# Completion semaphores for the attention weight loads in the front stage

A Trainium2 kernel in raw Bass, reviewed for correctness before it was run.

## The reference

~~~python
import numpy as np
import jax
import jax.numpy as jnp
def _softmax(x, axis=-1):
    return jax.nn.softmax(x, axis=axis)
def _gelu(x):
    return jax.nn.gelu(x, approximate=True)
def _silu(x):
    return jax.nn.silu(x)
def _sigmoid(x):
    return jax.nn.sigmoid(x)
def _layernorm(x, axis=-1, eps=1e-05):
    m = jnp.mean(x, axis=axis, keepdims=True)
    v = jnp.var(x, axis=axis, keepdims=True)
    return (x - m) / jnp.sqrt(v + eps)
def _scatter_add(tgt, idx, src, axis=0):
    return tgt.at[idx].add(src)
def _segment_sum(src, seg, n):
    return jax.ops.segment_sum(src, seg, n)
kernel_name = 'mk_prb_d1_jaxref_r4_de8ee5'
def setup_inputs(seed: int=0):
    np.random.seed(seed)
    _w = jnp.asarray
    def _L0_attn_setup():
        import jax, jax.numpy as jnp
        import numpy as np
        B, S, E, H, D = (1, 512, 256, 16, 64)
        LAM_INIT = 0.8
        LN_EPS = 1e-05
        key = jax.random.key(seed)
        ks = jax.random.split(key, 6)
        w = 0.02
        return {'X': jax.random.normal(ks[0], (B, S, E), dtype=jnp.float32), 'Wq': jax.random.normal(ks[1], (H, E, 2 * D), dtype=jnp.float32) * w, 'bq': jnp.zeros((H, 2 * D), dtype=jnp.float32), 'Wk': jax.random.normal(ks[2], (H, E, 2 * D), dtype=jnp.float32) * w, 'bk': jnp.zeros((H, 2 * D), dtype=jnp.float32), 'Wv': jax.random.normal(ks[3], (H, E, D), dtype=jnp.float32) * w, 'bv': jnp.zeros((H, D), dtype=jnp.float32), 'Wo': jax.random.normal(ks[4], (H * D, E), dtype=jnp.float32) * w, 'bo': jnp.zeros((E,), dtype=jnp.float32), 'gamma': jnp.ones((E,), dtype=jnp.float32), 'beta': jnp.zeros((E,), dtype=jnp.float32), 'lam': jnp.float32(0.5)}
    _L0_attn_in = _L0_attn_setup()
    def _L0_ffn_setup():
        import jax, jax.numpy as jnp
        import numpy as np
        B, S, D = (4, 512, 256)
        E, F = (8, 1024)
        key = jax.random.key(seed)
        ks = jax.random.split(key, 5)
        x = jax.random.normal(ks[0], (B, S, D), dtype=jnp.float32)
        switch_w = jax.random.normal(ks[1], (D, E), dtype=jnp.float32) * D ** (-0.5)
        switch_b = jnp.zeros((E,), dtype=jnp.float32)
        w1 = jax.random.normal(ks[2], (E, D, F), dtype=jnp.float32) * D ** (-0.5)
        b1 = jnp.zeros((E, F), dtype=jnp.float32)
        w2 = jax.random.normal(ks[3], (E, F, D), dtype=jnp.float32) * F ** (-0.5)
        b2 = jnp.zeros((E, D), dtype=jnp.float32)
        return {'x': x, 'switch_w': switch_w, 'switch_b': switch_b, 'w1': w1, 'b1': b1, 'w2': w2, 'b2': b2}
    _L0_ffn_in = _L0_ffn_setup()
    _d = {'L0_attn_X': _L0_attn_in['X'], 'L0_attn_Wq': _L0_attn_in['Wq'], 'L0_attn_bq': _L0_attn_in['bq'], 'L0_attn_Wk': _L0_attn_in['Wk'], 'L0_attn_bk': _L0_attn_in['bk'], 'L0_attn_Wv': _L0_attn_in['Wv'], 'L0_attn_bv': _L0_attn_in['bv'], 'L0_attn_Wo': _L0_attn_in['Wo'], 'L0_attn_bo': _L0_attn_in['bo'], 'L0_attn_gamma': _L0_attn_in['gamma'], 'L0_attn_beta': _L0_attn_in['beta'], 'L0_attn_lam': _L0_attn_in['lam'], 'L0_ffn_switch_w': _L0_ffn_in['switch_w'], 'L0_ffn_switch_b': _L0_ffn_in['switch_b'], 'L0_ffn_w1': _L0_ffn_in['w1'], 'L0_ffn_b1': _L0_ffn_in['b1'], 'L0_ffn_w2': _L0_ffn_in['w2'], 'L0_ffn_b2': _L0_ffn_in['b2']}
    _x0 = _d['L0_attn_X']
    _d['L0_attn_X'] = jax.random.normal(jax.random.fold_in(jax.random.key(seed), 1), (8, 512, 256), dtype=_x0.dtype)
    del _x0
    return _d
def reference(L0_attn_X, L0_attn_Wq, L0_attn_bq, L0_attn_Wk, L0_attn_bk, L0_attn_Wv, L0_attn_bv, L0_attn_Wo, L0_attn_bo, L0_attn_gamma, L0_attn_beta, L0_attn_lam, L0_ffn_switch_w, L0_ffn_switch_b, L0_ffn_w1, L0_ffn_b1, L0_ffn_w2, L0_ffn_b2):
    def _L0_attn_ref(X, Wq, bq, Wk, bk, Wv, bv, Wo, bo, gamma, beta, lam):
        import jax, jax.numpy as jnp
        import numpy as np
        B, S, E, H, D = (1, 512, 256, 16, 64)
        LAM_INIT = 0.8
        LN_EPS = 1e-05
        Q = jnp.einsum('bse,hec->bhsc', X, Wq) + bq[None, :, None, :]
        K = jnp.einsum('bse,hec->bhsc', X, Wk) + bk[None, :, None, :]
        V = jnp.einsum('bse,hed->bhsd', X, Wv) + bv[None, :, None, :]
        d = Wv.shape[-1]
        Q1, Q2 = (Q[..., :d], Q[..., d:])
        K1, K2 = (K[..., :d], K[..., d:])
        s = 1.0 / jnp.sqrt(jnp.float32(d))
        A1 = jnp.einsum('bhqd,bhkd->bhqk', Q1, K1) * s
        A2 = jnp.einsum('bhqd,bhkd->bhqk', Q2, K2) * s
        P = jax.nn.softmax(A1, axis=-1) - lam * jax.nn.softmax(A2, axis=-1)
        O = jnp.einsum('bhqk,bhkd->bhqd', P, V)
        Ocat = jnp.transpose(O, (0, 2, 1, 3)).reshape(O.shape[0], O.shape[2], -1)
        Y = Ocat @ Wo + bo
        mu = jnp.mean(Y, axis=-1, keepdims=True)
        var = jnp.var(Y, axis=-1, keepdims=True)
        Yn = (Y - mu) * jax.lax.rsqrt(var + LN_EPS) * gamma + beta
        return Yn * (1.0 - LAM_INIT)
    def _L0_ffn_ref(x, switch_w, switch_b, w1, b1, w2, b2):
        import jax, jax.numpy as jnp
        import numpy as np
        B, S, D = (4, 512, 256)
        E, F = (8, 1024)
        b, s, d = x.shape
        t = x.reshape(-1, d)
        logits = t @ switch_w + switch_b
        route_prob = jax.nn.softmax(logits, axis=-1)
        route_prob_max = jnp.max(route_prob, axis=-1)
        routes = jnp.argmax(route_prob, axis=-1)
        out = jnp.zeros_like(t)
        n_experts = w1.shape[0]
        for e in range(n_experts):
            h = jax.nn.gelu(t @ w1[e] + b1[e])
            y = h @ w2[e] + b2[e]
            mask = (routes == e)[:, None]
            out = jnp.where(mask, y, out)
        out = out * route_prob_max[:, None]
        return out.reshape(b, s, d)
    x = L0_attn_X
    xn = _layernorm(x, axis=-1)
    x = x + _L0_attn_ref(xn, L0_attn_Wq, L0_attn_bq, L0_attn_Wk, L0_attn_bk, L0_attn_Wv, L0_attn_bv, L0_attn_Wo, L0_attn_bo, L0_attn_gamma, L0_attn_beta, L0_attn_lam) + _L0_ffn_ref(xn, L0_ffn_switch_w, L0_ffn_switch_b, L0_ffn_w1, L0_ffn_b1, L0_ffn_w2, L0_ffn_b2)
    return x
_drawn_inputs = setup_inputs
def setup_inputs(seed=0):
    import zlib
    import numpy as np
    out = dict(_drawn_inputs(seed))
    spreads = {'L0_attn_bq': (0.0, 0.8),
     'L0_attn_bk': (0.0, 2.0),
     'L0_attn_bv': (0.0, 0.8),
     'L0_attn_bo': (0.0, 0.432),
     'L0_attn_gamma': (1.0, 0.2),
     'L0_attn_beta': (0.0, 0.464),
     'L0_ffn_switch_b': (0.0, 0.1),
     'L0_ffn_b1': (0.0, 0.309),
     'L0_ffn_b2': (0.0, 0.1)}
    factors = {'L0_attn_Wq': 8.0, 'L0_attn_Wk': 8.0, 'L0_attn_Wv': 5.894}
    for name, (base, spread) in spreads.items():
        noise = np.random.default_rng([zlib.crc32(name.encode()), seed]).standard_normal(out[name].shape)
        drawn = base * np.exp(spread * noise) if base else spread * noise
        out[name] = jnp.asarray(drawn.astype(out[name].dtype))
    for name, factor in factors.items():
        out[name] = (out[name] * factor).astype(out[name].dtype)
    return out
~~~

## The kernel before

This version failed with a semaphore race:

~~~text
SemaphoreRace: SP (I-67) increments semaphore 128:w_raw from 16 to 32 and is not ordered after Activation (I-3056)'s wait for it >= 16, which can be met by SP (I-55) (incremented it to 16) and also by this update: on hardware the wait may pass after either.
~~~

Parts that the change does not touch are left out, as marked.

~~~python
from contextlib import ExitStack
import concourse.bass as bass
from concourse import mybir
F32 = mybir.dt.float32
F32R = mybir.dt.float32r
I32 = mybir.dt.int32
U32 = mybir.dt.uint32
ALU = mybir.AluOpType
ACT = mybir.ActivationFunctionType
AXX = mybir.AxisListType.X
P = 128
B, S, E = 8, 512, 256
H, D = 16, 64
T = B * S
NT = T // P
KT = E // P
EPS = 1e-5
SCALE = float(D) ** -0.5
OUT_SCALE = 1.0 - 0.8
NE, F = 8, 1024
FT = F // P
FFN_TILE = 256
FFN_TILES = (T + NE * (FFN_TILE - 1)) // FFN_TILE
SLOTS = FFN_TILES * FFN_TILE
FS = FFN_TILE // P
MAXT = T // FFN_TILE
PAIRS = H // 2
QT = S // P
TPP = 2 * QT
ITERS = B * PAIRS // 2
WQK = KT * 2 * 2 * P
WPAIR = WQK + KT * 2 * D
C_ID, C_UP, C_J, C_T = 0, P, 2 * P, 2 * P + MAXT
C_TOKEN = C_T + FFN_TILES
CONSTS = C_TOKEN + NT
MOMENT_STEPS, RECIPROCAL_STEP = 9, 5
# ... lines 37 to 48 left out
    dve.wait_ge(s_root, roots)
    step(v.tensor_tensor(dif, root, root, ALU.mult))
    step(v.tensor_tensor(dif, dif, ve, ALU.mult))
    step(v.tensor_scalar(dif, dif, -0.5, 1.5, ALU.mult, ALU.add))
    step(v.tensor_tensor(rstd, root, dif, ALU.mult))
GROUP = 2 * P
GROUPS = T // GROUP
TURNS = ((0, 2), (2, 9), (9, 16))
ACT_GROUPS = 13
EX = 3
FIRST_V = 4
ROUTE_OPS = (2, 1, 3, 3, 0, 0, 0, 3, 3, 3, 2, 2, 2, 1)
FIRST_SHIFT = MOMENT_STEPS + 1
def front_stage(nc, ins, wp_d, xn_d, token_d, oT_d, consts, slot_u, prob, tile_expert):
    with ExitStack() as ctx:
        def sb(name, shape, dt=F32):
            return ctx.enter_context(nc.sbuf_tensor(name, shape, dt))
        def ps(name, shape):
            return ctx.enter_context(nc.psum_tensor(name, shape, F32))
        def sem(name):
            return ctx.enter_context(nc.semaphore(name))
        def then(first, second):
            with ExitStack() as early:
                was = [early.enter_context(nc.sbuf_tensor(*x)) for x in first]
            return was, [ctx.enter_context(nc.sbuf_tensor(*x)) for x in second]
        (xT,), (xl,) = then([("xT", [P, KT, T], F32)], [("xl", [P, KT, T], F32R)])
        xh = [sb(f"xh{b}", [P, KT, S], F32R) for b in range(2)]
        w = [sb(f"w{j}", [P, 2, WQK], F32R) for j in range(2)]
        wv = [sb(f"wv{a}", [P, 2, KT, 2, P], F32R) for a in range(2)]
        bias = sb("bias", [P, PAIRS, 4])
        bias_of = {"q": 0, "k": 2}
        bv = sb("bv", [P, PAIRS * P])
        lam = sb("lam", [P, 1])
        parts = {"q": [sb(f"q_parts{u}", [P, 2, S], F32R) for u in range(2)],
                 "k": [sb(f"k_parts{u}", [P, 2, S], F32R) for u in range(2)]}
        qs = [[sb(f"qs{j}{u}", [P, 2, S], F32R) for u in range(2)] for j in range(2)]
        ks = [[sb(f"ks{j}{u}", [P, 2, 2, S], F32R) for u in range(2)] for j in range(2)]
        v = [sb(f"v{a}", [P, QT, 2 * P]) for a in range(2)]
        raw = sb("raw0", [P, WPAIR])
        raws, (ex,) = then([(f"raw{p}", [P, WPAIR], F32) for p in (1, 2)], [("e", [P, EX, 2, S], F32)])
        raws = {0: raw, 1: raws[0], 2: raws[1]}
        pm = sb("pm", [P, 4, S])
        (xin,), pTs = then([("xin", [P, NT, E], F32)],
                           [(f"pT{j}{u}", [P, QT, S], F32) for j in range(2) for u in range(2)])
        pT = [pTs[0:2], pTs[2:4]]
        tne = [P, NT, NE]
        counts = [2 * (b - a) for a, b in TURNS]
        route, oT = then([("lg", tne, F32), ("ex_r", tne, F32), ("oh", tne, F32), ("inc", [P, NE, NT], F32),
                          ("exc", [P, NE, NT], F32), ("ones", [P, P], F32), ("col", [P, NT], F32),
                          ("den", [P, NT], F32)]
                         + [(f"stats{i}", [P, c, 6], F32) for i, c in enumerate(counts)]
                         + [(f"mom{i}", [P, 7, c], F32) for i, c in enumerate(counts)],
                         [(f"oT{j}", [P, 2, S], F32R) for j in range(2)])
        lg, exr, oh, inc, exc, ones, col, den = route[:8]
        stats, mom = route[8:8 + len(TURNS)], route[8 + len(TURNS):]
        flat = exr[:, :, :].rearrange("p t e -> p (t e)")
        more = flat[:, 0:NE * MAXT].rearrange("p (e j) -> p e j", j=MAXT)
        past = flat[:, 0:FFN_TILES * NE].rearrange("p (n e) -> p n e", e=NE)
        nmax = sb("nmax", [P, 2, 2])
        rsum, rrec, coef = sb("rsum", [P, 4, 2]), sb("rrec", [P, 4, 2]), sb("coef", [P, 4, 1])
        sw, swb, weight = sb("sw", [P, KT, NE]), sb("swb", [P, NE]), sb("weight", [P, NE])
        tiles, tile_end, base = sb("tiles", [P, NE]), sb("tile_end", [P, NE]), sb("base", [P, NE])
        te_f, no_token = sb("te_f", [P, FFN_TILES]), sb("no_token", [P, SLOTS // P])
        p_score = [ps(f"p_score{a}", [P, 2, S]) for a in range(2)]
        p_tr, p_pv = ps("p_tr", [P, QT, P]), ps("p_pv", [P, S])
        p_proj = [ps(f"p_proj{a}", [P, S]) for a in range(2)]
        pX = [p_score[a // 2][:, a % 2, :].rearrange("p (k s) -> p k s", s=GROUP) for a in range(4)]
        pL = p_pv[:, 0:NT * NE].rearrange("p (t e) -> p t e", e=NE)
        pC, pR = pL, p_pv[:, NT * NE:2 * NT * NE].rearrange("p (t e) -> p t e", e=NE)
        s_const, s_sw, s_bias = sem("n_const"), sem("n_sw"), sem("n_bias")
        s_x = [sem(f"n_x{n}") for n in range(GROUPS)]
        s_xst, s_stat, s_m, s_root, s_xn = sem("n_xst"), sem("n_stat"), sem("n_mom"), sem("n_root"), sem("n_xn")
        s_xnd = sem("n_xnd")
        s_xtr, s_xT, s_logit = sem("n_xtr"), sem("n_xT"), sem("n_logit")
        s_raw, s_wvhi, s_wvlo = sem("w_raw"), sem("w_vhi"), sem("w_vlo")
        s_wqs = sem("w_qs")
        s_wqhi, s_wqlo, s_wst = sem("w_qhi"), sem("w_qlo"), [sem(f"w_st{j}") for j in range(2)]
        s_ones, s_zero, s_zeroed = sem("r_ones"), sem("r_zero"), sem("r_zeroed")
        s_rd, s_re, s_rank, s_route = sem("r_dve"), sem("r_exp"), sem("r_rank"), sem("r_route")
        s_w, s_wv = [sem(f"a_w{j}") for j in range(2)], [sem(f"a_wv{a}") for a in range(2)]
        s_dup = [[sem(f"a_dup{j}{u}") for u in range(2)] for j in range(2)]
        s_xhi, s_xlo = sem("a_xhi"), sem("a_xlo")
        s_proj, s_hi, s_lo, s_vp, s_v = sem("a_proj"), sem("a_hi"), sem("a_lo"), sem("a_vp"), sem("a_v")
        s_score, s_max, s_exp = sem("a_score"), sem("a_max"), sem("a_exp")
        s_rec, s_coef, s_e1, s_comb = sem("a_rec"), sem("a_coef"), sem("a_e1"), sem("a_comb")
        s_tr, s_pT, s_pv, s_ohi, s_olo = sem("a_tr"), sem("a_pT"), sem("a_pv"), sem("a_ohi"), sem("a_olo")
        s_ost = [sem(f"a_ost{j}") for j in range(2)]
        s_scat, s_lam, s_bq = sem("a_scat"), sem("a_lam"), sem("a_bq")
        ident = consts[:, C_ID:C_ID + P]
        upper = consts[:, C_UP:C_UP + P]
        LAG = 4
        DUPS = 8
        NPAIRS = 2 * ITERS
        STEPS = NPAIRS * TPP
        QUARTERS = T // P
        SHIFTED, ONEHOT = 3, 9
        RANK_STEP = 6
        ORDER = ("q0", "k0", "q1", "k1")
        AT_STEP = {0: "q0", 1: "k0", 2: "q1", 3: "k1"}
        V_STEP = 6
        PV_STEP = {5: (0, 1), 7: (2, 3)}
        def batch_of(pair):
            return pair // PAIRS
        def weights(j, part, what, u, k):
            o = (0 if what == "q" else KT * 2 * P) + k * 2 * P + u * P
            return w[j][:, part, o:o + P]
        def x_part(batch, part, k, a, b):
            if part == 0:
                return xh[batch % 2][:, k, a:b]
            return xl[:, k, batch * S + a:batch * S + b]
        def raw_of(pair):
            return raws.get(pair, raw)
        def wv_of(pair, part):
            return wv[pair // 2 % 2][:, part, :, pair % 2, :]
        x_v = ins["x"].rearrange("(n s p) e -> n p s e", s=2, p=P)
        xn_v = xn_d.rearrange("(n s p) e -> n p s e", s=2, p=P)
        HALF = KT * 2 * P
        block = ctx.enter_context(nc.Block())
        @block.sync
        def _(sp):
            def load_x(n):
                sp.dma_start(xin[:, 2 * n:2 * n + 2, :], x_v[n]).then_inc(s_x[n], 16)
            def load_raw(pair):
                sp.dma_start(raw_of(pair)[:, :], ins["w_attn"][pair]).then_inc(s_raw, 16)
            def store_xn(n):
                sp.wait_ge(s_xn, 2 * n + 2)
                sp.dma_start(xn_v[n], xin[:, 2 * n:2 * n + 2, :]).then_inc(s_xst, 16)
            def store_w(pair):
                j = pair % 2
                sp.wait_ge(s_wvlo, pair + 1)
                sp.dma_start(wp_d[pair, :, :, WQK:WPAIR].rearrange("p a (k d) -> p a k d", d=P),
                             wv[pair // 2 % 2][:, :, :, j, :].bitcast(F32)).then_inc(s_wst[j], 16)
                sp.wait_ge(s_wqlo, 2 * pair + 2)
                sp.dma_start(wp_d[pair, :, :, 0:WQK], w[j][:, :, :].bitcast(F32)).then_inc(s_wst[j], 16)
            def load_w(pair):
                j = pair % 2
                sp.wait_ge(s_proj, 4 * (pair - 2) + 4)
                sp.dma_start(w[j][:, :, :].bitcast(F32), wp_d[pair % PAIRS, :, :, 0:WQK]).then_inc(s_w[j], 16)
            def load_wv(it):
                a = it % 2
                sp.wait_ge(s_vp, 2 * (it - 2) + 2)
                for c in range(2):
                    sp.dma_start(wv[a][:, :, :, c, :].bitcast(F32),
                                 wp_d[(2 * it + c) % PAIRS, :, :, WQK:WPAIR].rearrange("p a (k d) -> p a k d", d=P)
                                 ).then_inc(s_wv[a], 16)
            def spread(u, what, pair):
                j = pair % 2
                n = 4 * pair + 2 * u + (what == "k")
                sp.wait_ge(s_lo, n + 1)
                src = parts[what][u]
                for m in range(2):
                    a = src[m * D:(m + 1) * D]
                    if what == "q":
                        for part in range(2):
                            sp.dma_start(qs[j][u][part * D:(part + 1) * D, m, :].bitcast(F32),
                                         a[:, part, :].bitcast(F32)).then_inc(s_dup[j][u], 16)
                    else:
                        for half in range(2):
                            sp.dma_start(ks[j][u][half * D:(half + 1) * D, m, :, :].bitcast(F32),
                                         a[:, :, :].bitcast(F32)).then_inc(s_dup[j][u], 16)
            def store_o(pair):
                j, batch = pair % 2, batch_of(pair)
                sp.wait_ge(s_olo, pair + 1)
                sp.dma_start(oT_d[pair % PAIRS, :, :, batch * S:(batch + 1) * S], oT[j][:, :, :].bitcast(F32)
                             ).then_inc(s_ost[j], 16)
            load_x(0)
            load_x(1)
            sp.dma_start(consts[:, :], ins["consts"]).then_inc(s_const, 16)
            load_raw(0)
            for n in range(2, 5):
                load_x(n)
            sp.dma_start(sw[:, :, :], ins["sw"]).then_inc(s_sw, 16)
            sp.dma_start(bias[:, :, :], ins["attn_bias"]).then_inc(s_bias, 16)
            sp.dma_start(lam[:, :], ins["lam"]).then_inc(s_bias, 16)
            sp.dma_start(swb[:, :], ins["swb"]).then_inc(s_bias, 16)
            for n in range(5, 9):
                load_x(n)
            load_raw(1)
            for n in range(9, GROUPS):
                load_x(n)
            load_raw(2)
            sp.dma_start(bv[:, :], ins["bv"]).then_inc(s_bias, 16)
            for n in range(2):
                store_xn(n)
            sp.wait_ge(s_zero, 1)
            sp.dma_start(token_d.rearrange("(p n) a -> p (n a)", p=P), no_token[:, :]).then_inc(s_zeroed, 16)
            for n in range(2, 5):
                store_xn(n)
            for u in range(2):
                for what in "qk":
                    spread(u, what, 0)
            sp.wait_ge(s_wvlo, 1)
            sp.wait_ge(s_wqlo, 2)
            load_raw(3)
            for n in range(5, GROUPS):
                store_xn(n)
            for pair in range(3):
                store_w(pair)
# ... lines 247 to 260 left out
                        for what in "qk":
                            spread(u, what, pair + 1)
                if pair >= 2:
                    store_o(pair - 2)
            store_o(NPAIRS - 2)
            store_o(NPAIRS - 1)
            for j in range(2):
                sp.wait_ge(s_ost[j], 16 * ITERS)
        @block.gpsimd
        def _(pool):
            def split_x(quarter):
                batch, c = quarter // QT, quarter % QT * P
                hi, x = xh[batch % 2][:, :, c:c + P], xT[:, :, quarter * P:(quarter + 1) * P]
                if batch >= 2 and quarter % QT == 0:
                    pool.wait_ge(s_proj, 4 * PAIRS * (batch - 1))
                    pool.wait_ge(s_vp, PAIRS * (batch - 1))
                nc.gpsimd.tensor_copy(hi, x).then_inc(s_xhi, 1)
                pool.wait_ge(s_xhi, quarter - QT + 2)
                nc.gpsimd.tensor_tensor(xl[:, :, quarter * P:(quarter + 1) * P], x, hi.bitcast(F32), ALU.subtract
                                        ).then_inc(s_xlo, 1)
            def low_v(pair):
                pool.wait_ge(s_wvhi, pair + 1)
                src = raw_of(pair)[:, WQK:WPAIR].rearrange("p (k d) -> p k d", d=P)
                nc.gpsimd.tensor_tensor(wv_of(pair, 1), src, wv_of(pair, 0).bitcast(F32), ALU.subtract
                                        ).then_inc(s_wvlo, 1)
            def low_qk(pair, half):
                pool.wait_ge(s_wqhi, 2 * pair + half + 1)
                a, b = half * HALF, (half + 1) * HALF
                nc.gpsimd.tensor_tensor(w[pair % 2][:, 1, a:b], raw_of(pair)[:, a:b],
                                        w[pair % 2][:, 0, a:b].bitcast(F32), ALU.subtract).then_inc(s_wqlo, 1)
            nc.gpsimd.memset(ones[:, :], 1.0).then_inc(s_ones, 1)
            for e in range(NE):
                last_op = nc.gpsimd.memset(weight[:, e:e + 1], float(NE - e))
            last_op.then_inc(s_ones, 1)
            nc.gpsimd.memset(no_token[:, :], 0.0).then_inc(s_zero, 1)
            low_v(0)
            low_qk(0, 0)
            low_qk(0, 1)
            pool.wait_ge(s_xhi, 1)
            nc.gpsimd.tensor_tensor(xl[:, :, 0:S], xT[:, :, 0:S], xh[0][:, :, :].bitcast(F32), ALU.subtract
                                    ).then_inc(s_xlo, 1)
            low_v(1)
            low_qk(1, 0)
            low_qk(1, 1)
            low_v(2)
            low_qk(2, 0)
            low_qk(2, 1)
            for g in range(STEPS):
                pair, st = g // TPP, g % TPP
                it, t = g // (2 * TPP), g % (2 * TPP)
                pool.wait_ge(s_rec, g + 1)
                e1 = ex[:, g % EX, 0, :]
                nc.gpsimd.tensor_tensor(e1, e1, rrec[:, g % 4, 0:1].to_broadcast([P, S]), ALU.mult
                                        ).then_inc(s_e1, 1)
                if pair + 3 < PAIRS:
                    if st == 2:
                        low_v(pair + 3)
                    if st == 4:
                        low_qk(pair + 3, 0)
                    if st == 5:
                        low_qk(pair + 3, 1)
                if t == 0 and it + QT < QUARTERS:
                    split_x(it + QT)
                if t in (6, 14) and 1 <= it <= NT // 2:
                    c = 2 * (it - 1) + (t == 14)
                    if c == 0:
                        pool.wait_ge(s_route, 1)
                        pool.wait_ge(s_zeroed, 16)
                    pool.indirect_dma_start(
                        out=token_d, out_offset=bass.IndirectOffsetOnAxis(ap=slot_u[:, c:c + 1], axis=0),
                        in_=consts[:, C_TOKEN + c:C_TOKEN + c + 1], in_offset=None).then_inc(s_scat, 16)
            pool.wait_ge(s_scat, 16 * NT)
        @block.scalar
        def _(act):
            def high_v(pair):
                if pair >= 4:
                    act.wait_ge(s_wst[pair % 2], 32 * ((pair - 4) // 2 + 1))
                    act.wait_ge(s_vp, 2 * (pair // 2 - 2) + 2)
                act.wait_ge(s_raw, 16 * (pair + 1))
                src = raw_of(pair)[:, WQK:WPAIR].rearrange("p (k d) -> p k d", d=P)
                nc.scalar.copy(wv_of(pair, 0), src).then_inc(s_wvhi, 1)
            def scale_q(pair):
                wq = raw_of(pair)[:, 0:HALF]
                nc.scalar.activation(wq, wq, ACT.Identity, scale=SCALE).then_inc(s_wqs, 1)
            def high_qk(pair, half):
                a, b = half * HALF, (half + 1) * HALF
                if half == 0:
                    act.wait_ge(s_wqs, pair + 1)
                    if pair >= 2:
                        act.wait_ge(s_proj, 4 * (pair - 2) + 4)
                        act.wait_ge(s_wst[pair % 2], 32 * (pair // 2))
                nc.scalar.copy(w[pair % 2][:, 0, a:b], raw_of(pair)[:, a:b]).then_inc(s_wqhi, 1)
            def root(i):
                act.wait_ge(s_m, FIRST_SHIFT * i + RECIPROCAL_STEP)
                nc.scalar.activation(mom[i][:, 5, :], mom[i][:, 4, :], ACT.Sqrt).then_inc(s_root, 1)
            def normalise(i, n):
                if n == TURNS[i][0]:
                    act.wait_ge(s_m, FIRST_SHIFT * (i + 1))
                for s in range(2):
                    c = 2 * (n - TURNS[i][0]) + s
                    tile = xin[:, 2 * n + s, :]
                    nc.scalar.activation(tile, tile, ACT.Identity, bias=mom[i][:, 6, c:c + 1],
                                         scale=mom[i][:, 1, c:c + 1]).then_inc(s_xn, 1)
            def evacuate(n):
                act.wait_ge(s_xtr, n + 1)
                nc.scalar.copy(xT[:, :, n * GROUP:(n + 1) * GROUP], pX[n % 4]).then_inc(s_xT, 1)
            def high_part(pair, what):
                n = 4 * pair + ORDER.index(what)
                u, j = int(what[1]), pair % 2
                act.wait_ge(s_proj, n + 1)
                if pair >= 1:
                    act.wait_ge(s_dup[1 - j][u], 16 * DUPS * ((pair - 1) // 2 + 1))
                if n == 0:
                    act.wait_ge(s_bq, 1)
                b = bias[:, pair % PAIRS, bias_of[what[0]] + u:bias_of[what[0]] + u + 1]
                nc.scalar.activation(parts[what[0]][u][:, 0, :], p_proj[n % 2][:, :],
                                     ACT.Identity, bias=b).then_inc(s_hi, 1)
            def copy_pT(g):
                pair, st = g // TPP, g % TPP
                act.wait_ge(s_tr, g + 1)
                if g == 0:
                    act.wait_ge(s_xst, 16 * GROUPS)
                if st == 0 and pair >= 2:
                    act.wait_ge(s_pv, pair - 1)
                qt = st % QT
                nc.scalar.copy(pT[pair % 2][st // QT][:, :, qt * P:(qt + 1) * P], p_tr[:, :, :]).then_inc(s_pT, 1)
            def copy_o(pair):
                act.wait_ge(s_pv, pair + 1)
                if pair == 0:
                    act.wait_ge(s_route, 1)
                if pair >= 2:
                    act.wait_ge(s_ost[pair % 2], 16 * (pair // 2))
                nc.scalar.copy(oT[pair % 2][:, 0, :], p_pv[:, :]).then_inc(s_ohi, 1)
            act.wait_ge(s_raw, 16)
            scale_q(0)
            high_v(0)
            high_qk(0, 0)
            high_qk(0, 1)
            root(0)
            normalise(0, 0)
            normalise(0, 1)
            evacuate(0)
            evacuate(1)
            act.wait_ge(s_logit, 2)
            nc.scalar.copy(xh[0][:, :, :], xT[:, :, 0:S]).then_inc(s_xhi, 1)
            act.wait_ge(s_raw, 32)
            scale_q(1)
            high_v(1)
            high_qk(1, 0)
            high_qk(1, 1)
            root(1)
            normalise(1, 2)
            high_part(0, "q0")
            high_part(0, "k0")
            for n in range(3, 9):
                normalise(1, n)
                evacuate(n - 1)
                if n == 5:
                    high_part(0, "q1")
                if n == 6:
                    high_part(0, "k1")
            evacuate(8)
            act.wait_ge(s_raw, 48)
            scale_q(2)
            high_v(2)
            high_qk(2, 0)
            high_qk(2, 1)
            root(2)
            normalise(2, 9)
            for n in range(10, GROUPS):
                if n < ACT_GROUPS:
                    normalise(2, n)
                evacuate(n - 1)
            evacuate(GROUPS - 1)
            for g in range(STEPS):
                pair, st = g // TPP, g % TPP
                if st == 0 and pair >= 2:
                    copy_o(pair - 2)
                what = AT_STEP.get(st - 1)
                if what and pair + 1 < NPAIRS:
                    high_part(pair + 1, what)
                if g >= LAG:
                    copy_pT(g - LAG)
                for m in range(2):
                    act.wait_ge(s_max, g + 1)
                    if m == 0:
                        if g == 0:
                            act.wait_ge(s_wvlo, 3)
                            act.wait_ge(s_wqlo, 6)
                        if g >= EX:
                            act.wait_ge(s_comb, g - EX + 1)
                    nc.scalar.activation(ex[:, g % EX, m, :], p_score[g % 2][:, m, :], ACT.Exp,
                                         bias=nmax[:, g % 2, m:m + 1],
                                         accum_out=rsum[:, g % 4, m:m + 1]).then_inc(s_exp, 1)
                if g == 1:
                    act.wait_ge(s_rd, SHIFTED)
                    nc.scalar.activation(exr[:, :, :], lg[:, :, :], ACT.Exp).then_inc(s_re, 1)
                if pair + 3 < PAIRS:
                    if st == 1:
                        act.wait_ge(s_raw, 16 * (pair + 4))
                        high_v(pair + 3)
                    if st == 2:
                        scale_q(pair + 3)
                    if st == 3:
                        high_qk(pair + 3, 0)
                    if st == 4:
                        high_qk(pair + 3, 1)
            for g in range(STEPS - LAG, STEPS):
                copy_pT(g)
            copy_o(NPAIRS - 2)
            copy_o(NPAIRS - 1)
        @block.vector
        def _(dve):
            vec = nc.vector
            def shift_and_scale(i):
                a, b = TURNS[i]
                for n in range(a, b):
                    dve.wait_ge(s_x[n], 16)
                    for s in range(2):
                        vec.bn_stats(stats[i][:, 2 * (n - a) + s, :], xin[:, 2 * n + s, :]).then_inc(s_stat, 1)
                dve.wait_ge(s_stat, 2 * b)
                done = [0]
                def step(ins_):
                    done[0] += 1
                    ins_.then_inc(s_m, 1)
                    dve.wait_ge(s_m, FIRST_SHIFT * i + done[0])
                moments(nc, dve, step, stats[i], mom[i], s_root, i + 1)
                step(vec.scalar_tensor_tensor(out=mom[i][:, 6, :], in0=mom[i][:, 0, :], scalar=-1.0,
                                              in1=mom[i][:, 1, :], op0=ALU.mult, op1=ALU.mult))
            def normalise(n):
                for s in range(2):
                    c = 2 * (n - TURNS[2][0]) + s
                    tile = xin[:, 2 * n + s, :]
                    vec.tensor_scalar(tile, tile, mom[2][:, 0, c:c + 1], mom[2][:, 1, c:c + 1],
                                      ALU.subtract, ALU.mult).then_inc(s_xnd, 1)
            def routing():
                done = [0]
                def step(ins_):
                    done[0] += 1
                    ins_.then_inc(s_rd, 1)
                def ready():
                    dve.wait_ge(s_rd, done[0])
                dve.wait_ge(s_bias, 64)
                dve.wait_ge(s_logit, NT // 2)
                step(vec.tensor_tensor(lg[:, :, :], pL, swb[:, :].unsqueeze(1).to_broadcast(tne), ALU.add))
                yield
                ready()
                step(vec.tensor_reduce(col[:, :], lg[:, :, :], AXX, ALU.max))
                yield
                ready()
                step(vec.tensor_tensor(lg[:, :, :], lg[:, :, :], col[:, :].unsqueeze(2).to_broadcast(tne),
                                       ALU.subtract))
                yield
                ready()
                dve.wait_ge(s_re, 1)
                step(vec.tensor_reduce(den[:, :], exr[:, :, :], AXX, ALU.add))
                yield
                ready()
                step(vec.reciprocal(prob[:, :], den[:, :]))
                yield
                step(vec.tensor_scalar(oh[:, :, :], lg[:, :, :], 0.0, None, ALU.is_equal))
                yield
                ready()
                dve.wait_ge(s_ones, 2)
                step(vec.tensor_tensor(exr[:, :, :], oh[:, :, :], weight[:, :].unsqueeze(1).to_broadcast(tne),
                                       ALU.mult))
                yield
                ready()
                step(vec.tensor_reduce(col[:, :], exr[:, :, :], AXX, ALU.max))
                yield
                ready()
                step(vec.tensor_tensor(oh[:, :, :], exr[:, :, :], col[:, :].unsqueeze(2).to_broadcast(tne),
                                       ALU.is_equal))
                yield
# ... lines 535 to 638 left out
            for g in range(STEPS):
# ... lines 640 to 655 left out
                if st == 1 and pair >= 2:
                    low_o(pair - 2)
                for _ in range(ROUTE_OPS[g] if g < len(ROUTE_OPS) else 0):
                    next(route_on)
            assert next(route_on, "over") == "over"
# ... lines 661 to 668 left out
        def _(pe):
            def transpose_x(n):
                if n >= ACT_GROUPS:
                    pe.wait_ge(s_xnd, 2 * (n - ACT_GROUPS) + 2)
                else:
                    pe.wait_ge(s_xn, 2 * n + 2)
                if n >= 4:
# ... lines 676 to 694 left out
            def project(pair, what):
# ... lines 696 to 705 left out
                if what == "q0":
                    if pair < PAIRS:
                        pe.wait_ge(s_wqlo, 2 * pair + 2)
                    else:
                        pe.wait_ge(s_w[j], 16 * ((pair - PAIRS) // 2 + 1))
                    pe.wait_ge(s_xlo, QT * batch + 1)
# ... lines 712 to 716 left out
            def values(n, projected):
# ... lines 718 to 722 left out
                if half == 0:
                    if it < QT:
                        pe.wait_ge(s_wvlo, 2 * it + 2)
                    else:
                        pe.wait_ge(s_wv[it % 2], 32 * ((it - QT) // 2 + 1))
                    pe.wait_ge(s_xlo, QT * batch + 1)
# ... lines 729 to 813 left out
def ffn_and_output_stage(nc, ins, xn_d, token_d, ys_d, oT_d, consts, tile_expert, slot_u, prob, out):
    with ExitStack() as ctx:
        def sb(name, shape, dt=F32):
            return ctx.enter_context(nc.sbuf_tensor(name, shape, dt))
        def ps(name, shape):
            return ctx.enter_context(nc.psum_tensor(name, shape, F32))
        def sem(name):
            return ctx.enter_context(nc.semaphore(name))
        HG = FT // 2
        SC = SLOTS // P
        assert SC <= P
        G, R, GROUPS = 2 * P, 4, T // (2 * P)
        OPS = 3
        o_shape = [P, 2, PAIRS, G]
        def then(first, second):
            with ExitStack() as early:
                was = [early.enter_context(nc.sbuf_tensor(*x)) for x in first]
            return was, [ctx.enter_context(nc.sbuf_tensor(*x)) for x in second]
# ... lines 832 to 875 left out
        THREE = ((0, 0), (0, 1), (1, 0))
        LOOPED = FFN_TILES - 1
        assert LOOPED % 2 == 0 and LOOPED >= 6
        class Turn:
            def __init__(self, n, j, half, exact):
                self.n, self.j, self.half, self.exact = n, j, half, exact
                self.half_next = half + 1 if j == 1 else half
                self.half_before = half - 1 if j == 0 else half
            def after(self, k):
                return self.n >= k if self.exact else True
            def has(self, k):
                return self.n + k < FFN_TILES if self.exact else True
        def turns(body, before_last=None, after_third=None):
            def run(engine):
# ... lines 890 to 903 left out
        def _(sp):
# ... lines 905 to 907 left out
            def load(dst, j, name, e, signal):
                src = ins[name][bass.ds(e, 1)]
                if len(dst.shape) == 3:
                    sp.dma_start(dst[:, :, :], src.rearrange("a p k f -> (a p) k f")).then_inc(signal[j], 16)
                else:
                    sp.dma_start(dst[:, :], src.rearrange("a p f -> (a p) f")).then_inc(signal[j], 16)
            e = expert(0)
# ... lines 915 to 939 left out
            def store(n, j):
                sp.wait_ge(s_yb, n + 1)
                sp.dma_start(ys_v[bass.ds(n, 1)].rearrange("a p s e -> (a p) s e"), y[j][:, :, :]
                             ).then_inc(s_st[j], 16)
            sp.dma_start(wo[:, :, :], ins["wo"]).then_inc(s_wo, 16)
            sp.dma_start(rows[:, :, :], ins["out_rows"]).then_inc(s_rows_in, 16)
            x_v = ins["x"].rearrange("(n s p) e -> n p s e", s=2, p=P)
            out_v = out.rearrange("(n s p) e -> n p s e", s=2, p=P)
            oT_v = oT_d.rearrange("h p c t -> p c h t")
# ... lines 949 to 1069 left out
        def _(dve):
# ... lines 1071 to 1099 left out
            def body(t):
                n, j = t.n, t.j
                for g in range(HG):
# ... lines 1103 to 1107 left out
                    if t.has(1):
                        if g < KT:
                            w1_high(n + 1, 1 - j, t.half_next, g, not t.after(1))
                        else:
                            w1_low(n + 1, 1 - j, g - KT)
                if t.has(1):
# ... lines 1114 to 1238 left out
def build(nc, ins, out):
    wp_d = nc.dram_tensor("weight_parts_scratch", [PAIRS, P, 2, WPAIR], F32).ap()
    xn_d = nc.dram_tensor("xn_scratch", [T, E], F32).ap()
    token_d = nc.dram_tensor("token_scratch", [SLOTS, 1], F32).ap()
    ys_d = nc.dram_tensor("ys_scratch", [SLOTS, E], F32).ap()
    oT_d = nc.dram_tensor("oT_scratch", [PAIRS, P, 2, T], F32).ap()
    with ExitStack() as ctx:
        def sb(name, shape, dt=F32):
            return ctx.enter_context(nc.sbuf_tensor(name, shape, dt))
        consts = sb("consts", [P, CONSTS])
        slot_u, prob = sb("slot_u", [P, NT], U32), sb("prob", [P, NT])
        tile_expert = sb("tile_expert", [P, FFN_TILES], I32)
        front_stage(nc, ins, wp_d, xn_d, token_d, oT_d, consts, slot_u, prob, tile_expert)
        ffn_and_output_stage(nc, ins, xn_d, token_d, ys_d, oT_d, consts, tile_expert, slot_u, prob, out)
def kernel(L0_attn_X, L0_attn_Wq, L0_attn_bq, L0_attn_Wk, L0_attn_bk, L0_attn_Wv, L0_attn_bv, L0_attn_Wo,
           L0_attn_bo, L0_attn_gamma, L0_attn_beta, L0_attn_lam, L0_ffn_switch_w, L0_ffn_switch_b,
# ... lines 1255 to 1271 left out
    arrays = {
# ... lines 1273 to 1275 left out
        "swb": wide(L0_ffn_switch_b),
        "w_attn": np.concatenate([by_pair(L0_attn_Wq, 2 * D), by_pair(L0_attn_Wk, 2 * D),
                                  by_pair(L0_attn_Wv, D)], axis=2),
        "attn_bias": np.concatenate([a(L0_attn_bq).T.reshape(P, PAIRS, 2), a(L0_attn_bk).T.reshape(P, PAIRS, 2)],
# ... lines 1280 to 1291 left out
    ins = {k: nc.dram_tensor("in_" + k, x.shape, F32, kind="ExternalInput").ap() for k, x in arrays.items()}
    out = nc.dram_tensor("out", [T, E], F32, kind="ExternalOutput").ap()
    build(nc, ins, out)
    r = run_bass_kernel_spmd(nc, [{"in_" + k: x for k, x in arrays.items()}], core_ids=[0])
    return r.results[0]["out"].reshape(B, S, E)
~~~

## The change

The front stage stages each head pair's raw attention weights in SBUF: pairs 0, 1 and 2 have buffers of their own and later pairs reuse the first. The change gives each raw buffer its own completion semaphore, so loads in flight together no longer count on one. A helper `loaded(pair)` computes the threshold for a pair, and `high_v` and `scale_q` call it where the data is first read. The separate waits before those calls are removed.

~~~diff
--- before.py
+++ after.py
@@ -119,9 +119,9 @@
         s_x = [sem(f"n_x{n}") for n in range(GROUPS)]
         s_xst, s_stat, s_m, s_root, s_xn = sem("n_xst"), sem("n_stat"), sem("n_mom"), sem("n_root"), sem("n_xn")
         s_xnd = sem("n_xnd")
         s_xtr, s_xT, s_logit = sem("n_xtr"), sem("n_xT"), sem("n_logit")
-        s_raw, s_wvhi, s_wvlo = sem("w_raw"), sem("w_vhi"), sem("w_vlo")
+        s_raw, s_wvhi, s_wvlo = [sem(f"w_raw{a}") for a in range(3)], sem("w_vhi"), sem("w_vlo")
         s_wqs = sem("w_qs")
         s_wqhi, s_wqlo, s_wst = sem("w_qhi"), sem("w_qlo"), [sem(f"w_st{j}") for j in range(2)]
         s_ones, s_zero, s_zeroed = sem("r_ones"), sem("r_zero"), sem("r_zeroed")
         s_rd, s_re, s_rank, s_route = sem("r_dve"), sem("r_exp"), sem("r_rank"), sem("r_route")
@@ -168,9 +168,9 @@
         def _(sp):
             def load_x(n):
                 sp.dma_start(xin[:, 2 * n:2 * n + 2, :], x_v[n]).then_inc(s_x[n], 16)
             def load_raw(pair):
-                sp.dma_start(raw_of(pair)[:, :], ins["w_attn"][pair]).then_inc(s_raw, 16)
+                sp.dma_start(raw_of(pair)[:, :], ins["w_attn"][pair]).then_inc(s_raw[pair if pair < 3 else 0], 16)
             def store_xn(n):
                 sp.wait_ge(s_xn, 2 * n + 2)
                 sp.dma_start(xn_v[n], xin[:, 2 * n:2 * n + 2, :]).then_inc(s_xst, 16)
             def store_w(pair):
@@ -331,16 +331,19 @@
                         in_=consts[:, C_TOKEN + c:C_TOKEN + c + 1], in_offset=None).then_inc(s_scat, 16)
             pool.wait_ge(s_scat, 16 * NT)
         @block.scalar
         def _(act):
+            def loaded(pair):
+                act.wait_ge(s_raw[pair if pair < 3 else 0], 16 if pair < 3 else 16 * (pair - 1))
             def high_v(pair):
                 if pair >= 4:
                     act.wait_ge(s_wst[pair % 2], 32 * ((pair - 4) // 2 + 1))
                     act.wait_ge(s_vp, 2 * (pair // 2 - 2) + 2)
-                act.wait_ge(s_raw, 16 * (pair + 1))
+                loaded(pair)
                 src = raw_of(pair)[:, WQK:WPAIR].rearrange("p (k d) -> p k d", d=P)
                 nc.scalar.copy(wv_of(pair, 0), src).then_inc(s_wvhi, 1)
             def scale_q(pair):
+                loaded(pair)
                 wq = raw_of(pair)[:, 0:HALF]
                 nc.scalar.activation(wq, wq, ACT.Identity, scale=SCALE).then_inc(s_wqs, 1)
             def high_qk(pair, half):
                 a, b = half * HALF, (half + 1) * HALF
@@ -390,9 +393,8 @@
                     act.wait_ge(s_route, 1)
                 if pair >= 2:
                     act.wait_ge(s_ost[pair % 2], 16 * (pair // 2))
                 nc.scalar.copy(oT[pair % 2][:, 0, :], p_pv[:, :]).then_inc(s_ohi, 1)
-            act.wait_ge(s_raw, 16)
             scale_q(0)
             high_v(0)
             high_qk(0, 0)
             high_qk(0, 1)
@@ -402,9 +404,8 @@
             evacuate(0)
             evacuate(1)
             act.wait_ge(s_logit, 2)
             nc.scalar.copy(xh[0][:, :, :], xT[:, :, 0:S]).then_inc(s_xhi, 1)
-            act.wait_ge(s_raw, 32)
             scale_q(1)
             high_v(1)
             high_qk(1, 0)
             high_qk(1, 1)
@@ -419,9 +420,8 @@
                     high_part(0, "q1")
                 if n == 6:
                     high_part(0, "k1")
             evacuate(8)
-            act.wait_ge(s_raw, 48)
             scale_q(2)
             high_v(2)
             high_qk(2, 0)
             high_qk(2, 1)
@@ -456,9 +456,8 @@
                     act.wait_ge(s_rd, SHIFTED)
                     nc.scalar.activation(exr[:, :, :], lg[:, :, :], ACT.Exp).then_inc(s_re, 1)
                 if pair + 3 < PAIRS:
                     if st == 1:
-                        act.wait_ge(s_raw, 16 * (pair + 4))
                         high_v(pair + 3)
                     if st == 2:
                         scale_q(pair + 3)
                     if st == 3:
~~~

## The check

The check is the build for the chip, then a run in the instruction-level simulator with its race detector on. The run must end, and the outputs must be finite and agree with the reference within bounds. The ways it can end:

A. it passes
B. a data race: two accesses to the same memory (SBUF, PSUM or DRAM) that nothing orders, a PSUM bank conflict among them
C. a semaphore race: a wait that different increments can meet, or an increment or clear that is not ordered with a wait and can change what the wait sees
D. deadlock or hang: instructions wait on each other for ever, whether the build finds the cycle, the simulator stops, or the run times out
E. NaN or inf turns up in an output or on the way
F. wrong values: finite, but they differ from the reference by more than the check allows
G. a read of memory that was never written or still holds another tile's data, or an access out of bounds
H. the build refuses the kernel: no space, an operand or instruction that the hardware rules do not allow, or a check of the builder such as low-precision accumulation
I. the chip stops the program with an error

## The review, before the run

**Changed counts.** `raw_of` maps pairs 0, 1 and 2 to three buffers and pairs 3 and up back to `raw`. `s_raw[0]` therefore counts pair 0 (16), pair 3 (32), pair 4 (48) and so on. `loaded` waits for `16 * (pair - 1)`, which gives 32 for pair 3 and 48 for pair 4. The numbers match. `s_raw[1]` and `s_raw[2]` get one load each and are waited on at 16.

**Next increment of `s_raw[0]`.** `load_raw(3)` follows `sp.wait_ge(s_wvlo, 1)` and `sp.wait_ge(s_wqlo, 2)`. Pool raises these only after ScalarE's `high_v(0)` and both `high_qk(0, …)`, which follow ScalarE's waits at 16. The update is ordered after those waits, and the overwrite of `raw` after its last readers. The reported race is closed. The Trainium skill's DMA page asks for one semaphore per in-flight buffer, and these loads now have that.

**Safe on inspection.**
- `scale_q` writes in place and `high_qk` waits on `s_wqs`.
- `ex` overlays raw1 and raw2, but ScalarE waits `s_wvlo` 3 and `s_wqlo` 6 before the first exp.
- Each `s_x[n]` has one DMA.
- The `xh[0]` copy is ordered behind `s_logit`.
- The front stage now has 77 semaphores by count, starting near number 100, which stays within 256.

**Least trusted place: SP's program order against ScalarE's.** The previous run stopped near the first ScalarE wait, so nothing later had been exercised.

ScalarE, after `evacuate(8)`, runs `scale_q(2)`, `high_v(2)` and `high_qk(2, 0)`, and only then `root(2)` and `normalise(2, 9)`. For pair 2, `high_qk` executes `act.wait_ge(s_wst[pair % 2], 32 * (pair // 2))`, which is `s_wst[0] >= 32`. Only `store_w` raises that semaphore, so both DMAs of `store_w(0)` must finish first.

SP issues `store_w(0)` in `for pair in range(3): store_w(pair)`. That loop stands after `for n in range(5, GROUPS): store_xn(n)`. `store_xn(9)` waits for `s_xn >= 20`. When ScalarE reaches `high_qk(2, 0)` it has normalised groups 0 to 8, which is 18 increments. The next two come from `normalise(2, 9)`, behind the blocked wait.

The cycle is closed:
- ScalarE `high_qk(2, 0)` needs SP `store_w(0)`.
- SP `store_w(0)` is behind SP `store_xn(9)`.
- `store_xn(9)` needs ScalarE `normalise(2, 9)`, which is behind `high_qk(2, 0)`.

VectorE cannot break the cycle. Its `normalise` raises `s_xnd` and needs `mom[2]`, whose square root is `root(2)`, also behind the blocked wait.

**A second stall on the same path.** `store_xn` waits `s_xn >= 2 * n + 2` for every group. ScalarE normalises only groups below `ACT_GROUPS = 13`, for a total of 26. `store_xn(13)` wants 28. Groups 13 to 15 signal `s_xnd`, which `transpose_x` uses and `store_xn` does not.

**A later semaphore race, not reached.** The first DMA of `store_w(2)` waits only for `s_wvlo >= 3`. It can raise `s_wst[0]` before ScalarE's wait at 32, because that wait stands after `high_v(2)`. With 16 from pair 0 and 16 from pair 2 the wait could pass too early. SP must first pass `store_xn(9)`, so the hang comes first.

**What could come earlier.** The VectorE lines that prepare `bias` and `lam` are not shown. A partial wait on `s_bias`, which counts four DMAs, would be a race before the hang. The visible wait is the full 64.

A 2%, B 4%, C 7%, D 83%, E 0.5%, F 1.5%, G 1%, H 0.5%, I 0.5%

Forecast: D

## The result

The version deadlocked.

~~~text
DeadlockException: Deadlock detected!
simulate(): machine quiescent with 41 timeline(s) still parked — deadlock:
  core 0 I-100: parked on SemWait { wait: SyncWait { sync_type: semaphore, id: 157, ant_name: Some("a_lo"), wait_mode: sem_ge_imm, wait_value: Some(3), wait_reg: None }, receive_overhead_ns: 0 }
  core 0 I-14072: parked on SemWait { wait: SyncWait { sync_type: semaphore, id: 123, ant_name: Some("n_xn"), wait_mode: sem_ge_imm, wait_value: Some(20), wait_reg: None }, receive_overhead_ns: 12 }
  core 0 I-1801: parked on SemWait { wait: SyncWait { sync_type: semaphore, id: 134, ant_name: Some("w_qhi"), wait_mode: sem_ge_imm, wait_value: Some(5), wait_reg: None }, receive_overhead_ns: 35 }
  core 0 I-1803: parked on DeviceAcquire { device: Engine { engine: Pool, component: WAIT_STAGE }, role: OTHER, parts: DeviceParts { mask: 65535, mode: 0 } }
  core 0 I-1805: parked on DeviceAcquire { device: Engine { engine: Pool, component: WAIT_STAGE }, role: OTHER, parts: DeviceParts { mask: 65535, mode: 0 } }
  core 0 I-1806: parked on DeviceAcquire { device: Engine { engine: Pool, component: WAIT_STAGE }, role: OTHER, parts: DeviceParts { mask: 65535, mode: 0 } }
  core 0 I-1808: parked on DeviceAcquire { device: Engine { engine: Pool, component: WAIT_STAGE }, role: OTHER, parts: DeviceParts { mask: 65535, mode: 0 } }
  core 0 I-1810: parked on DeviceAcquire { device: Engine { engine: Pool, component: WAIT_STAGE }, role: OTHER, parts: DeviceParts { mask: 65535, mode: 0 } }
  core 0 I-1812: parked on DeviceAcquire { device: Engine { engine: Pool, component: WAIT_STAGE }, role: OTHER, parts: DeviceParts { mask: 65535, mode: 0 } }
  core 0 I-1814: parked on DeviceAcquire { device: Engine { engine: Pool, component: WAIT_STAGE }, role: OTHER, parts: DeviceParts { mask: 65535, mode: 0 } }
  core 0 I-1816: parked on DeviceAcquire { device: Engine { engine: Pool, component: WAIT_STAGE }, role: OTHER, parts: DeviceParts { mask: 65535, mode: 0 } }
  core 0 I-1824: parked on DeviceAcquire { device: Engine { engine: Pool, component: ISSUE_QUEUE }, role: OTHER, parts: DeviceParts { mask: 65535, mode: 0 } }
  core 0 I-3129: parked on SemWait { wait: SyncWait { sync_type: semaphore, id: 136, ant_name: Some("w_st0"), wait_mode: sem_ge_imm, wait_value: Some(32), wait_reg: None }, receive_overhead_ns: 8 }
  core 0 I-3130: parked on DeviceAcquire { device: Engine { engine: Activation, component: WAIT_STAGE }, role: OTHER, parts: DeviceParts { mask: 65535, mode: 0 } }
  core 0 I-3132: parked on DeviceAcq
~~~

## The repair

A later version passed the same check. Against the failing version:

~~~diff
--- before.py
+++ after.py
@@ -165,19 +165,22 @@
         HALF = KT * 2 * P
         block = ctx.enter_context(nc.Block())
         @block.sync
         def _(sp):
             def load_x(n):
                 sp.dma_start(xin[:, 2 * n:2 * n + 2, :], x_v[n]).then_inc(s_x[n], 16)
             def load_raw(pair):
                 sp.dma_start(raw_of(pair)[:, :], ins["w_attn"][pair]).then_inc(s_raw[pair if pair < 3 else 0], 16)
             def store_xn(n):
-                sp.wait_ge(s_xn, 2 * n + 2)
+                if n >= ACT_GROUPS:
+                    sp.wait_ge(s_xnd, 2 * (n - ACT_GROUPS) + 2)
+                else:
+                    sp.wait_ge(s_xn, 2 * n + 2)
                 sp.dma_start(xn_v[n], xin[:, 2 * n:2 * n + 2, :]).then_inc(s_xst, 16)
             def store_w(pair):
                 j = pair % 2
                 sp.wait_ge(s_wvlo, pair + 1)
                 sp.dma_start(wp_d[pair, :, :, WQK:WPAIR].rearrange("p a (k d) -> p a k d", d=P),
                              wv[pair // 2 % 2][:, :, :, j, :].bitcast(F32)).then_inc(s_wst[j], 16)
                 sp.wait_ge(s_wqlo, 2 * pair + 2)
                 sp.dma_start(wp_d[pair, :, :, 0:WQK], w[j][:, :, :].bitcast(F32)).then_inc(s_wst[j], 16)
             def load_w(pair):
@@ -226,30 +229,32 @@
             load_raw(1)
             for n in range(9, GROUPS):
                 load_x(n)
             load_raw(2)
             sp.dma_start(bv[:, :], ins["bv"]).then_inc(s_bias, 16)
             for n in range(2):
                 store_xn(n)
             sp.wait_ge(s_zero, 1)
             sp.dma_start(token_d.rearrange("(p n) a -> p (n a)", p=P), no_token[:, :]).then_inc(s_zeroed, 16)
-            for n in range(2, 5):
+            store_w(0)
+            for n in range(2, 4):
                 store_xn(n)
-            for u in range(2):
-                for what in "qk":
-                    spread(u, what, 0)
-            sp.wait_ge(s_wvlo, 1)
-            sp.wait_ge(s_wqlo, 2)
+            for what in "qk":
+                spread(0, what, 0)
             load_raw(3)
-            for n in range(5, GROUPS):
+            for n in range(4, 9):
                 store_xn(n)
-            for pair in range(3):
-                store_w(pair)
+            store_w(1)
+            for what in "qk":
+                spread(1, what, 0)
+            for n in range(9, GROUPS):
+                store_xn(n)
+            store_w(2)
             for pair in range(NPAIRS):
                 if pair + 2 < PAIRS and pair >= 1:
                     store_w(pair + 2)
                     if pair + 3 < PAIRS:
                         load_raw(pair + 3)
                 if PAIRS <= pair + 2 < NPAIRS:
                     if pair + 2 < PAIRS + 2:
                         for p in range(PAIRS):
                             sp.wait_ge(s_wst[p % 2], 32 * (p // 2 + 1))
~~~

## Which parts matter

Each of these was run through the same check:

- only the part of the repair at lines 174 to 174 (from `sp.wait_ge(s_xn, 2 * n + 2)`) of the failing version: deadlocked, as before
- only the part of the repair at lines 235 to 246 (from `for n in range(2, 5):`) of the failing version: deadlocked, as before

## Why

**Where each engine stands.** The message gives the state directly.

- ScalarE is at I-3129, waiting for `w_st0` to reach 32. The instructions queued behind it are Activation's. This is `high_qk(2, 0)`: `act.wait_ge(s_wst[pair % 2], 32 * (pair // 2))` with pair 2.
- Pool's I-1801 waits for `w_qhi` >= 5. That is `low_qk(2, 0)` (2 * 2 + 0 + 1), which needs the copy ScalarE has not made.
- I-14072 waits for `n_xn` >= 20. The blocks are written in the order sync, gpsimd, scalar, vector, tensor, so this high number belongs to the tensor block: `transpose_x(9)`, with 2 * 9 + 2 = 20. ScalarE has normalised groups 0 to 8, which is 18.
- I-100 waits for `a_lo` >= 3. In `spread`, `sp.wait_ge(s_lo, n + 1)` with n = 4 * 0 + 2 * 1 + 0 gives 3, so this is `spread(1, "q", 0)`. In the previous run's message I-67 is `load_raw(1)`. Counting SP's visible calls from there, one number per wait and per DMA, puts this wait and its first DMA at 99 and 100.

**The cycle.** SP's order is `store_xn(2..4)`, the four `spread` calls, `load_raw(3)`, `store_xn(5..15)`, then `store_w(0)`. ScalarE's order is `high_qk(2, 0)`, then `root(2)`, then `normalise(2, 9)`.

ScalarE waits for `store_w(0)`, the first to raise `s_wst[0]`. SP has not reached it, because it stopped at `spread(1, "q", 0)`. The third `s_lo` increment is made in lines left out. The Pool and ScalarE blocks are printed whole and do not raise `s_lo`, and TensorE writes only PSUM, so VectorE is the likely producer. VectorE's third turn waits for `root(2)`, behind ScalarE's blocked wait, which would close the loop if that increment stands after the turn. Its parked line is not in the printed part of the message.

The visible code holds the cycle even without that link. Past the spreads, SP would stop at `store_xn(9)`, which needs `s_xn` >= 20, and the two missing increments come from `normalise(2, 9)`.

**A second, separate stall.** `sp.wait_ge(s_xn, 2 * n + 2)` asks for 28 at group 13. ScalarE normalises 13 groups, so `s_xn` ends at 26. Groups 13 to 15 signal `s_xnd`.

These lines are outside the change. The earlier semaphore race ended the previous run before they mattered. The new `s_raw` semaphores took that race away, and no run shows a fault in them.

**The repair.** Moving `store_w(0)` to just after the `token_d` store breaks the cycle. It waits only for Pool's work on pair 0, and the waits before it on SP are met by ScalarE's first turn and Pool's first memsets. The `ACT_GROUPS` branch at line 174 removes the count of 28.

Each part alone still deadlocked, so both are needed. With line 174 alone, `store_w(0)` stays behind the spreads and `store_xn(9)`. With the reorder alone, SP must stop at `store_xn(13)`; that run's message is not printed, so the exact stop is read from the code. Both parts cure the fault, because every wait now has a reachable producer.

**What stays open.** The reorder ran only as one block. Whether moving `spread(1, …)`, `store_w(1)` and `load_raw(3)` is needed is not settled. The two waits dropped before `load_raw(3)` are repeated inside `store_w(0)`. Keeping `store_w(2)` after `store_xn(9)` orders its increments of `s_wst[0]` after ScalarE's wait at 32. The smaller repair of moving `store_w(0)` alone, together with line 174, was not run.

## On a chip

It would hang on a chip too. Each engine takes its instruction stream in order and meets the same semaphore waits, and those in the cycle can never be satisfied; the Trainium skill's page "Debugging Trainium Hangs" names an unsatisfiable set of semaphore waits as a usual cause of a hang. This rests on the code and that page, and no chip run is shown.

## The review in hindsight

The letter was right. The step that decided it was setting `high_qk(2, 0)`'s wait for `s_wst[0]` against the place of `store_w(0)` on SP, with `s_xn` counted as 18 against 20. The second stall, 28 against 26, was also right, and the part runs bear out that it needs its own repair.

Two things were off. The review put SP's stop at `store_xn(9)`, but SP parked earlier, at `spread(1, "q", 0)` on `a_lo` >= 3. The `n_xn` >= 20 in the message is TensorE's `transpose_x(9)`. The four `spread` calls stand before `store_xn(5)` in the printed code, and the review never mentioned their `s_lo` waits. Why the third was not met depends on lines left out, so only the omission counts.

The other flaw is the "later semaphore race". The review said `store_w(2)` "can raise `s_wst[0]` before ScalarE's wait at 32". In this program order it cannot: `store_w(2)` follows `store_xn(9)`, which needs increments that ScalarE issues only after that wait. The review's own cycle contained the fact that rules it out.

## What to carry to other kernels

When a run stopped at an early fault, the code after that point is unproven, so a repair of that fault calls for a review of the whole program order and not only of the changed lines. For each wait, find the instruction that raises the semaphore, then list every wait that precedes it on its own engine and check that none needs work behind the first wait. When work is divided between two engines that signal different semaphores, count the maximum each can reach and compare it with every consumer's threshold. Two independent stalls can lie on one path, and removing one still leaves a deadlock.
